# A change to a kernel

A Trainium2 kernel in raw Bass. Each change is traced through the code before it is run; then its result is given, and at the end why.

## The inputs

The reference program's inputs, by name, type and shape:

~~~text
x: float32 [64, 128, 256]
adj: float32 [64, 128, 128]
L0_gnn_Wq: float32 [256, 256]
L0_gnn_bq: float32 [256]
L0_gnn_Wk: float32 [256, 256]
L0_gnn_bk: float32 [256]
L0_gnn_Wv: float32 [256, 256]
L0_gnn_bv: float32 [256]
L0_gnn_Wo: float32 [256, 256]
L0_gnn_bo: float32 [256]
L0_gnn_g1: float32 [256]
L0_gnn_b1: float32 [256]
L0_gnn_g2: float32 [256]
L0_gnn_b2: float32 [256]
L0_gnn_Wf1: float32 [256, 1024]
L0_gnn_bf1: float32 [1024]
L0_gnn_Wf2: float32 [1024, 256]
L0_gnn_bf2: float32 [256]
L1_gnn_W1: float32 [256, 256]
L1_gnn_a_src1: float32 [8, 32]
L1_gnn_a_dst1: float32 [8, 32]
L1_gnn_g1: float32 [256]
L1_gnn_b1: float32 [256]
L1_gnn_W2: float32 [256, 256]
L1_gnn_a_src2: float32 [1, 256]
L1_gnn_a_dst2: float32 [1, 256]
L1_gnn_g2: float32 [256]
L1_gnn_b2: float32 [256]
~~~

## The kernel

This version passes the check below. Parts that the changes do not touch are left out, as marked.

~~~python
from contextlib import ExitStack
import concourse.bass as bass
from concourse import mybir
F32 = mybir.dt.float32
F32R = mybir.dt.float32r
ALU = mybir.AluOpType
ACT = mybir.ActivationFunctionType
AX = mybir.AxisListType.X
P = 128
D = 256
KT = D // P
G = 4
W4 = G * P
H = 8
HD = D // H
HA = HD + 1
FF = 4 * D
FT = FF // P
LOGIT_SCALE = HD ** -0.5
LOG_3_4 = -0.2876820724517809
EXP_LIMIT = 66.0
AVW = 96
ROWS = 40
TROW = 96
def wait_for(eng, sem, value):
    if isinstance(value, int) and value <= 0:
        return
    eng.wait_ge(sem, value)
def build(nc, x, adj, wq, bq, wk, bk, wv, bv, wo, bo, g1, b1, g2, b2, wf1, bf1, wf2, bf2,
          w1, as1, ad1, lg1, lb1, w2, as2, ad2, lg2, lb2, out):
    NG = x.shape[0]
    NC = NG // G
    assert x.shape[1:] == (P, D) and NC >= 4 and NC % 2 == 0
    ctx = ExitStack()
    with ctx:
        def sb(name, shape, dt=F32):
            return ctx.enter_context(nc.sbuf_tensor(name, shape, dt))
        def sem(name):
            return ctx.enter_context(nc.semaphore(name))
        def psum(name):
            return ctx.enter_context(nc.psum_tensor(name, [P, 512], F32))
        base_of_x = (nc.sbuf_base + 31) // 32 * 32
        x_all = sb("x_all", [P, NG * D])
        adj_in = [sb(f"adj_in{r}", [P, G, P]) for r in range(2)]
        ident = sb("ident", [P, P])
        neg_half = sb("neg_half", [P, G])
        zero_g = sb("zero_g", [P, G])
        eps_l0 = sb("eps_l0", [P, G])
        eps_l1 = sb("eps_l1", [P, G])
        whl = {}
        for name, kt, n in (("wq", KT, D), ("wk", KT, D), ("wv", KT, D), ("wf1", KT, FF),
                            ("wf2", FT, D), ("w1", KT, D), ("w2", KT, D), ("wst1", KT, P), ("wst2", KT, P)):
            whl[name] = [sb(f"{name}_{part}", [P, kt, n], F32R) for part in ("hi", "lo")]
        wo_sb = sb("wo_sb", [P, KT, D])
        bo_bc, bf2_bc, c1_bc, c2_bc = (sb(n, [P, D]) for n in ("bo_bc", "bf2_bc", "c1_bc", "c2_bc"))
        warm = sb("warm", [P, G])
        cols = sb("cols", [P, 40])
        bcol = sb("bcol", [P, 14])
        sel = sb("sel", [P, H, P], F32R)
# ... lines 60 to 65 stand in the diff
        mv = sb("mv", [P, G, 2])
        ve = sb("ve", [P, G])
        rstd = sb("rstd", [P, G])
        neg_mr = sb("neg_mr", [P, G])
        xn = sb("xn", [P, G, D])
        xh = sb("xh", [P, KT, W4], F32R)
        xl = sb("xl", [P, KT, W4], F32R)
        REGION = 58 * 1024
        base_of_region = (nc.sbuf_base + 31) // 32 * 32
        sb("region", [P, REGION // 4 + 8])
        def overlay(base, limit):
            at = [base]
            def alloc(name, shape, dt=F32):
                t = nc.alloc_sbuf_tensor_at(name, shape, dt, offset=at[0])
                n = 4
                for d in shape[1:]:
                    n *= d
                at[0] += (n + 31) // 32 * 32
                assert at[0] <= limit, name
# ... lines 85 to 95 left out
        wag = o("wag", [P, 2, 2, KT, H])
        wst = o("wst", [P, 2, KT, P])
        wc = o("wc", [P, 2, KT, ROWS])
        grp = o("grp", [ROWS, 16])
# ... lines 100 to 103 left out
        v_sb = [o(f"v{r}", [P, G * H * HA]) for r in range(2)]
# ... lines 105 to 119 left out
        hb = [o(f"hb{r}", [P, G * H * HA + AVW - HA]) for r in range(2)]
        bq_sb = [o(f"bqs{r}", [P, G, 24]) for r in range(2)]
        rp = [o(f"rp{r}", [P, W4], F32R) for r in range(2)]
        tmx = o("tmx", [24, G])
        tms = o("tms", [ROWS, G])
        u_sb = o("u_sb", [ROWS, W4])
        rb = o("rb", [P, W4])
        pp = [o(f"pp{r}", [P, G, P]) for r in range(2)]
        o_sb = o("o_sb", [P, G, H * HA])
# ... lines 129 to 131 left out
        F = [psum("F0"), psum("F1")]
        BK = ctx.enter_context(nc.psum_tensor("BK", [P, 6, 512], F32))
        LE = BK[:, 0:4, :].rearrange("p r (q n) -> p r q n", n=P)
        O_ps = BK[:, 4, 0:H * HA].rearrange("p (h c) -> p h c", c=HA)
        D_O = (3, 4, 5, 3)
        def head_out(bank, h):
            return BK[:, bank, h * HA:h * HA + AVW]
        def head_in(t, g, h):
            return t[:, (g * H + h) * HA:(g * H + h) * HA + AVW]
        AT_ps = BK[:, 4, 0:D]
        WO_ps = BK[:, 5, 0:D]
        w_in = [sem("w_in_qkvo"), sem("w_in_ff"), sem("w_in_l1"), sem("w_in_cols"), sem("w_in_rows")]
        s_ident = sem("s_ident")
        setup_dve = sem("setup_dve")
        setup_pe = sem("setup_pe")
        setup_act = sem("setup_act")
        setup_pool = sem("setup_pool")
        s_clear = sem("s_clear")
        x_in = [sem("x_in0"), sem("x_in1")]
        adj_ld = [sem("adj_ld0"), sem("adj_ld1")]
        ln_st, ln_mv, ln_ve, ln_rs, ln_xn, ln_t, ln_xh, ln_xl = (
            sem(n) for n in ("ln_st", "ln_mv", "ln_ve", "ln_rs", "ln_xn", "ln_t", "ln_xh", "ln_xl"))
        ln_mr = sem("ln_mr")
        ln_nm = sem("ln_nm")
        adj_t = sem("adj_t")
        sp_gates = sem("sp_gates")
        a_et, a_ft, a_qk, a_qkev, a_v, a_vev = (sem(n) for n in ("a_et", "a_ft", "a_qk", "a_qkev", "a_v", "a_vev"))
        a_l, a_nm, a_e, a_tt, a_pt, a_o, a_rs, a_ri, a_att, a_at, a_ac, a_wo, a_x = (
            sem(n) for n in ("a_l", "a_nm", "a_e", "a_tt", "a_pt", "a_o", "a_rs", "a_ri", "a_att", "a_at", "a_ac",
                             "a_wo", "a_x"))
        a_xb = sem("a_xb")
        b_xb = sem("b_xb")
        c_xb, d_xb = sem("c_xb"), sem("d_xb")
# ... lines 165 to 171 stand in the diff
        C_START, Y_START = 1, 16
        CA, CB, CC, CD = 0, NC, 2 * NC, 3 * NC
        EPS = {CA: eps_l0, CB: eps_l0, CC: eps_l1, CD: eps_l1}
        def nm_count(c, first):
            return c if first == CA else c - (CC - NC)
        def xs(i, g):
            return x_all[:, bass.ds((i * G + g) * D, D)]
        def chunks(eng, step, n=NC):
            for i in range(2):
                step(i, 0, i)
            with eng.Fori(1, n // 2 - 1) as t:
                step(t * 2, t, 0)
# ... lines 184 to 189 stand in the diff
        setup_at = {}
        block = ctx.enter_context(nc.Block())
        small_cols = [(b1, 0), (bq, 2), (bk, 4), (bv, 6), (g1, 8), (g2, 10), (b2, 12), (bf1, 14),
                      (lb1, 22), (lg1, 24), (lb2, 26), (lg2, 28)]
        @block.vector
        def _(dve):
            def stats(c, i, g):
                dve.bn_stats(st[:, g, :], xs(i, g)).then_inc(ln_st, 1)
            def aggr(c):
                for g in range(G):
                    dve.bn_aggr(mv[:, g, :], st[:, g, :]).then_inc(ln_mv, 1)
            def normalise(c, i, graphs=range(G)):
                dve.wait_ge(ln_rs, c + 1)
                wait_for(dve, ln_t, c * KT)
                for g in graphs:
                    dve.tensor_scalar(xn[:, g, :], xs(i, g), mv[:, g, 0:1], rstd[:, g:g + 1],
                                      ALU.subtract, ALU.mult).then_inc(ln_xn, 1)
            def ln_lo(c):
                for kt in range(KT):
                    dve.wait_ge(ln_xh, c * KT + kt + 1)
                    dve.tensor_tensor(xl[:, kt, :], F[kt][:], xh[:, kt, :].bitcast(F32), ALU.subtract).then_inc(ln_xl, 1)
            steps = [0]
            def done(ins):
                steps[0] += 1
                ins.then_inc(setup_dve, 1)
            def settle():
                dve.wait_ge(setup_dve, steps[0])
            def split(name, gain_at):
                hi, lo, w = whl[name][0], whl[name][1], stage[name]
                kts = w.shape[1]
                for kt in range(kts):
                    if gain_at is None:
                        done(dve.tensor_copy(hi[:, kt, :], w[:, kt, :]))
                    else:
                        done(dve.tensor_scalar(hi[:, kt, :], w[:, kt, :], cols[:, gain_at + kt:gain_at + kt + 1], None, ALU.mult))
                settle()
                for kt in range(kts):
                    if gain_at is None:
                        done(dve.tensor_tensor(lo[:, kt, :], w[:, kt, :], hi[:, kt, :].bitcast(F32), ALU.subtract))
                    else:
                        done(dve.scalar_tensor_tensor(out=lo[:, kt, :], in0=w[:, kt, :], scalar=cols[:, gain_at + kt:gain_at + kt + 1],
                                                      in1=hi[:, kt, :].bitcast(F32), op0=ALU.mult, op1=ALU.subtract))
            for n in range(2):
                done(dve.memset(wst[:, n], 0.0))
                done(dve.memset(wc[:, n], 0.0))
                done(dve.memset(wa[:, n], 0.0))
            done(dve.memset(exp_bias[:], LOG_3_4 - 1.0))
# ... lines 237 to 249 left out
            done(dve.tensor_tensor(bcol[:, 0:4], BK[:, 4, 0:4], cols[:, 2:6], ALU.add))
            done(dve.tensor_tensor(bv_col[:], BK[:, 4, 4:6], cols[:, 6:8], ALU.add))
            settle()
            done(dve.tensor_scalar(bcol[:, 0:2], bcol[:, 0:2], LOGIT_SCALE, None, ALU.mult))
            setup_at["projections"] = steps[0]
            def setup_rows():
                for n, b in enumerate((bv_col[:], cols[:, 22:24], cols[:, 26:28])):
                    done(dve.tensor_copy(b_wide[n][:], b.unsqueeze(2).to_broadcast([P, KT, P])))
                dve.wait_ge(s_ident, 6)
                done(dve.tensor_reduce(grp[:], ident[0:ROWS, :].rearrange("p (a b) -> p a b", b=8), AX, ALU.add))
                done(dve.tensor_tensor(sel[:], ident[:, 0:H].unsqueeze(2).to_broadcast([P, H, P]),
                                       ident[:, 32:32 + H].unsqueeze(2).to_broadcast([P, H, P]), ALU.add))
                done(dve.tensor_copy(sel_d[:], ident[:, 0:1].to_broadcast([P, P])))
                settle()
                done(dve.tensor_tensor(grp[:, 8:9], grp[:, 0:1], grp[:, 4:5], ALU.add))
                done(dve.tensor_tensor(grp[:, 9:10], grp[:, 1:2], grp[:, 2:3], ALU.add))
                settle()
                done(dve.tensor_tensor(sgn[:], grp[:, 8:9], grp[:, 9:10], ALU.subtract))
# ... lines 268 to 273 stand in the diff
                    w = stage[name]
                    for side in range(2):
                        settle()
                        done(dve.tensor_tensor(prod[:], w[:], a_bc[2 * layer + side][:].unsqueeze(1).to_broadcast([P, KT, D]), ALU.mult))
                        settle()
                        done(dve.tensor_reduce(wa[:, layer, side, :, 0:heads], prod[:].rearrange("p k (h d) -> p k h d", h=heads), AX, ALU.add))
                    settle()
                    for side in range(2):
# ... lines 282 to 289 stand in the diff
                    hi, lo = whl[f"wst{layer + 1}"]
                    done(dve.tensor_copy(hi[:], wst[:, layer]))
                    settle()
                    done(dve.tensor_tensor(lo[:], wst[:, layer], hi[:].bitcast(F32), ALU.subtract))
                setup_at["rows"] = steps[0]
            def setup_biases():
                dve.wait_ge(setup_pe, 2)
# ... lines 297 to 303 stand in the diff
            def a_ft_out(i, par):
                dve.wait_ge(a_et, i + 1)
                f = ft_sb[par][:].rearrange("p g n -> p (g n)")
                dve.scalar_tensor_tensor(out=f, in0=F[0][:], scalar=1.0 / 3.0, in1=f, op0=ALU.add, op1=ALU.mult).then_inc(a_ft, 1)
            def a_max(sp, half):
                if half == 0:
                    dve.wait_ge(a_l, sp + 1)
                dve.tensor_reduce(nmx[:, half * H:(half + 1) * H].rearrange("p (r q) -> p r q", r=2), LE[:, 2 * half:2 * half + 2],
                                  AX, ALU.max, negate=True).then_inc(a_nm, 1)
            def a_pt_out(sp, par, pp, r):
                dve.wait_ge(a_tt, sp * 4 + (r + 1))
                f = ft_sb[par][:, 2 * pp:2 * pp + 2, :].unsqueeze(2).to_broadcast([P, 2, KT, P])
                dve.tensor_tensor(pt_sb[pp][:, 4 * r:4 * r + 4, :].rearrange("p (g t) n -> p g t n", t=KT),
                                  LE[:, r].rearrange("p (g t) n -> p g t n", t=KT), f, ALU.mult).then_inc(a_pt, 1)
            def a_norm(s):
                dve.wait_ge(a_o, s + 1)
                dve.tensor_scalar(rsum[:], O_ps[:, :, HD], 1e-6, None, ALU.max).then_inc(a_rs, 1)
# ... lines 321 to 324 left out
                dve.tensor_tensor(att[:].rearrange("p (h d) -> p h d", d=HD), O_ps[:, :, 0:HD],
                                  rinv[:].unsqueeze(2).to_broadcast([P, H, HD]), ALU.mult).then_inc(a_att, 1)
            def a_resid(i, g, s):
                dve.wait_ge(a_wo, s + 1)
                dve.wait_ge(a_xb, i * G + g + 1)
                dve.tensor_tensor(xs(i, g), WO_ps, xs(i, g), ALU.add).then_inc(a_x, 1)
# ... lines 331 to 334 left out
                        dve.wait_ge(a_x, G)
                    elif par == 0:
                        dve.wait_ge(x_in[1], (half + 1) * 16)
                    else:
                        dve.wait_ge(x_in[0], (half + 2) * 16)
                for n in graphs:
                    stats(i + CA + 1, 0 if final else i + 1, n)
            def a_step(i, half, par):
                first, tail = (isinstance(i, int) and i == n for n in (0, NC))
                for pp in range(2):
                    s, sp = i * G + (2 * pp - G), i * 2 + (pp - 2)
                    back = not (isinstance(s, int) and s < 2)
                    old = not (isinstance(s, int) and s < 3)
                    if not first:
                        a_max(sp, 0)
                    if pp == 0:
# ... lines 351 to 367 stand in the diff
                        a_norm(s - 1)
                    if not first:
                        a_pt_out(sp, 1 - par, pp, 2)
                        a_pt_out(sp, 1 - par, pp, 3)
                    if pp == 0 and not tail:
                        a_stats(i, half, par, (2, 3))
                        dve.wait_ge(ln_st, (i + CA + 2) * G)
                    if back:
                        a_resid(*((i - 2, 2) if pp == 0 else (i - 1, 0)), s - 2)
                    if pp == 0 and not tail:
                        aggr(i + CA + 1)
                if first:
                    setup_biases()
            chunks(dve, a_step)
            a_step(NC, NC // 2, 0)
            a_norm(NG - 2)
            a_resid(NC - 1, 1, NG - 3)
            a_norm(NG - 1)
            a_resid(NC - 1, 2, NG - 2)
            a_resid(NC - 1, 3, NG - 1)
            def b_step(i, half, par):
# ... lines 389 to 394 left out
                    dve.tensor_tensor(gl[:, f, :], gf[f % 2][:], gh[:, f, :].bitcast(F32), ALU.subtract).then_inc(b_gl, 1)
                    if f == 0:
                        dve.wait_ge(*((b_x, G) if final else (a_x, (i + 2) * G)))
                    if f < 2:
                        stats(i + CB + 1, nxt, 2 * f)
                        stats(i + CB + 1, nxt, 2 * f + 1)
                    if f == 2:
                        aggr(i + CB + 1)
                    if f == 4:
                        normalise(i + CB + 1, nxt)
                ln_lo(i + CB + 1)
                for g in range(G):
                    dve.wait_ge(b_o, i * G + g + 1)
                    dve.wait_ge(b_xb, i * G + g + 1)
                    dve.tensor_tensor(xs(i, g), BK[:, 4 + g % 2, 0:D], xs(i, g), ALU.add).then_inc(b_x, 1)
            chunks(dve, b_step)
# ... lines 411 to 443 stand in the diff
                    dve.wait_ge(*((c_x, C_START + G) if final else (b_x, (i + 2) * G)))
                for g in graphs:
                    stats(i + CC + 1, 0 if final else i + 1, g)
            def rows_max_and_aggr(i, first):
                more = not (isinstance(i, int) and i == NC - 1 and first == CD)
                if more:
                    dve.wait_ge(ln_st, (i + first + 2) * G)
                rows_max(i + (first - CC))
                if more:
                    aggr(i + first + 1)
            def c1_front(i, par, h):
                if h == 1:
                    if not (isinstance(i, int) and i == 0):
                        ln_lo(i + CC)
                    next_stats(i, (0, 1))
                if h == 2:
                    next_stats(i, (2, 3))
                if h == 3:
                    rows_max_and_aggr(i, CC)
# ... lines 463 to 469 stand in the diff
            def c_scale(i, par, h):
                dve.wait_ge(c_bc, i * H + h + 1)
                dve.wait_ge(c_gt, i + 1)
                wait_for(dve, c_o, i * H + (h - 1))
                for g in range(G):
                    r = dve.scalar_tensor_tensor(out=pp[h % 2][:, g, :], in0=BK[:, h % 2, g * P:(g + 1) * P],
                                                 scalar=bq_sb[par][:, g, 16 + h:17 + h], in1=gt_sb[par][:, g, :],
                                                 op0=ALU.max, op1=ALU.mult)
                r.then_inc(c_pp, 1)
            def c_recip(i):
                dve.wait_ge(c_ev, i * G + G)
                wait_for(dve, c_att, i * G + C_START)
                dve.reciprocal(crec[:], o_sb[:].rearrange("p g (h c) -> p g h c", c=HA)[:, :, :, HD]).then_inc(c_rec, 1)
            def c1_step(i, half, par):
                back = not (isinstance(i, int) and i == 0)
                for h in range(H):
                    if back:
                        c_scale(i - 1, 1 - par, h)
                    c1_front(i, par, h)
                    if h == 1 and back and not (isinstance(i, int) and i == 1):
                        c_recip(i - 2)
            dve.wait_ge(b_x, NG)
            dve.memset(tms[:], 0.0).then_inc(c_zero, 1)
            dve.memset(rb[:], 0.0).then_inc(c_zero, 1)
            for r in range(2):
                dve.memset(hb[r][:, G * H * HA:], 0.0).then_inc(c_zero, 1)
                dve.memset(rp[r][:].bitcast(F32), 0.0).then_inc(c_zero, 1)
            dve.wait_ge(c_zero, 6)
            chunks(dve, c1_step)
            for h in range(H):
                c_scale(NC - 1, (NC - 1) % 2, h)
                if h == 0:
                    c_recip(NC - 2)
            c_recip(NC - 1)
            def d_scale(i, par):
                dve.wait_ge(d_bc, i + 1)
                dve.wait_ge(c_gt, i + NC + 1)
                wait_for(dve, d_o, i * G)
                for g in range(G):
                    dve.scalar_tensor_tensor(out=pp[0][:, g, :], in0=BK[:, 0, g * P:(g + 1) * P],
                                             scalar=bq_sb[par][:, g, 16:17], in1=gt_sb[par][:, g, :],
                                             op0=ALU.max, op1=ALU.mult).then_inc(d_pp, 1)
            def d_recip(i, g):
                dve.wait_ge(d_o, i * G + g + 1)
                dve.reciprocal(crec[:, g, 0:1], BK[:, D_O[g], D:D + 1]).then_inc(d_rec, 1)
            def d_norm(i, half, par, g):
                if g == 0:
                    dve.wait_ge(y_out[par], half * 16 + Y_START)
                dve.wait_ge(d_rec, i * G + g + 1)
                dve.wait_ge(d_xb, i * G + g + 1)
                dve.scalar_tensor_tensor(out=y_sb[par][:, g, :], in0=BK[:, D_O[g], 0:D], scalar=crec[:, g, 0:1],
                                         in1=xs(i, g), op0=ALU.mult, op1=ALU.add).then_inc(d_y, 1)
            def c2_step(i, half, par):
# ... lines 523 to 526 left out
                    d_scale(i - 1, 1 - par)
                if more:
                    for g in range(2 if back else 0, G):
                        if not back and g == 0:
                            dve.wait_ge(c_x, C_START + NG)
                        stats(i + CD + 1, i + 1, g)
                rows_max_and_aggr(i, CD)
                rows_exponent(i + NC, 1)
                for g in range(3):
                    if back:
                        d_recip(i - 1, g)
                prev = (i - 1, half - (1 - par), 1 - par)
                if more:
                    normalise(i + CD + 1, i + 1, (3,))
                if back:
                    d_norm(*prev, 0)
# ... lines 543 to 549 stand in the diff
                    d_recip(i - 1, 3)
                    d_norm(*prev, 3)
                if early:
                    stats(i + CD + 2, i + 2, 1)
            chunks(dve, c2_step)
            d_scale(NC - 1, 1)
            for g in range(G):
                d_recip(NC - 1, g)
                d_norm(NC - 1, NC // 2 - 1, 1, g)
        @block.sync
        def _(sp):
            def gate(sem, value):
                if isinstance(value, int) and value <= 0:
                    return
                sp.wait_ge(sem, value)
                sp.sem_inc(sp_gates, 1)
# ... lines 566 to 617 left out
        def _(pool):
# ... lines 619 to 630 left out
            def add_bias(i, first, bias, signal):
                for g in range(G):
                    pool.wait_ge(ln_xn, (i + first) * G + G)
                    pool.tensor_tensor(xs(i, g), xs(i, g), bias[:], ALU.add).then_inc(signal, 1)
            def setup_gains():
                pool.wait_ge(w_in[2], 32)
                pool.wait_ge(w_in[1], 32)
                for name, gain_at in FF_L1:
                    if gain_at is not None:
                        w = stage[name]
                        pool.tensor_tensor(scaled[name][:], w[:],
                                           cols[:, gain_at:gain_at + KT].unsqueeze(2).to_broadcast([P, KT, w.shape[2]]),
                                           ALU.mult).then_inc(setup_pool, 1)
# ... lines 644 to 650 left out
            def rstd_of(c, eps):
                pool.wait_ge(ln_mv, c * G + G)
                pool.tensor_tensor(ve[:], mv[:, :, 1], eps[:], ALU.add).then_inc(ln_ve, 1)
                pool.wait_ge(ln_ve, c + 1)
                pool.tensor_tensor(rstd[:], ve[:], neg_half[:], ALU.pow).then_inc(ln_rs, 1)
            def neg_mean_of(c, first):
                pool.wait_ge(ln_rs, c + 1)
                pool.tensor_tensor(ve[:], mv[:, :, 0], rstd[:], ALU.mult).then_inc(ln_mr, 1)
# ... lines 659 to 664 left out
            for first, last in ((CA, NC - 1), (CB, NC - 1), (CC, NC - 1), (CD, NC - 1)):
# ... lines 666 to 688 left out
                def rows_lo(e, par):
                    pool.wait_ge(c_rp, e + 1)
                    pool.tensor_tensor(rp[par][32:40, :], rb[32:40, :], rp[par][32:40, :].bitcast(F32), ALU.subtract).then_inc(c_lo, 1)
                    pool.wait_ge(c_lo, e + 1)
                def residual(i):
                    for g in range(G):
                        pool.wait_ge(c_rec, i + 1)
                        wait_for(pool, c_x, i * G + C_START)
                        pool.tensor_tensor(atc[:, g, :].rearrange("p (h d) -> p h d", d=HD),
                                           o_sb[:, g, :].rearrange("p (h c) -> p h c", c=HA)[:, :, 0:HD],
                                           crec[:, g, :].unsqueeze(2).to_broadcast([P, H, HD]), ALU.mult).then_inc(c_att, 1)
                    for g in range(G):
                        pool.wait_ge(c_xb, i * G + g + 1)
                        pool.wait_ge(c_att, i * G + g + 1 + C_START)
                        pool.tensor_tensor(xs(i, g), atc[:, g, :], xs(i, g), ALU.add).then_inc(c_x, 1)
# ... lines 704 to 708 left out
        def _(act):
            for vec, at in small_cols:
                n = vec.shape[0] // P
                with nc.allow_non_contiguous_dma("a vector as columns"):
                    act.dma_start(cols[:, at:at + n], vec.rearrange("(k p) -> p k", p=P)).then_inc(w_in[3], 16)
# ... lines 714 to 717 left out
            def setup_hi():
                act.wait_ge(setup_pool, 3)
                act.wait_ge(w_in[1], 32)
                for name, gain_at in FF_L1:
                    act.activation(whl[name][0][:], (stage if gain_at is None else scaled)[name][:], ACT.Copy).then_inc(setup_act, 1)
            def ln_hi(c):
                for kt in range(KT):
                    act.wait_ge(ln_t, c * KT + kt + 1)
                    act.activation(xh[:, kt, :], F[kt][:], ACT.Copy).then_inc(ln_xh, 1)
            def a_adj(i, par):
                act.wait_ge(adj_t, i + 1)
                act.activation(ft_sb[par][:].rearrange("p g n -> p (g n)"), F[0][:], ACT.Exp,
                               bias=exp_bias[:, 0:1], scale=2.0).then_inc(a_et, 1)
            def a_qk_out(i, par, n):
                dst = (q_sb, k_sb)[n // 2][par][:, n % 2, :]
                act.wait_ge(a_qk, i * 4 + n + 1)
                act.activation(dst, F[(n + 1) % 2][:], ACT.Identity, bias=bcol[:, n:n + 1],
                               scale=LOGIT_SCALE if n < 2 else 1.0).then_inc(a_qkev, 1)
            def a_v_out(i, par, n):
                act.wait_ge(a_v, i * 2 + n + 1)
                for e in range(2):
                    r = act.activation(v_sb[par][:, (2 * n + e) * H * HA:(2 * n + e + 1) * H * HA].rearrange("p (h c) -> p h c", c=HA)[:, :, 0:HD],
                                       F[1 - n][:, e * D:(e + 1) * D].rearrange("p (h c) -> p h c", c=HD), ACT.Copy)
                r.then_inc(a_vev, 1)
            def a_exps(sp, r):
                if r % 2 == 0:
                    act.wait_ge(a_nm, sp * 2 + (r // 2 + 1))
                for q in range(4):
                    j = 4 * r + q
                    e = act.activation(e_sb[:, j, :], LE[:, r, q, :], ACT.Exp, bias=nmx[:, j:j + 1], scale=1.0)
                e.then_inc(a_e, 1)
            def a_att_copy(s):
                act.wait_ge(a_at, s + 1)
                wait_for(act, a_wo, s)
                act.activation(att_t[:], AT_ps, ACT.Copy).then_inc(a_ac, 1)
            def normalise(i, first, graphs):
# ... lines 754 to 762 left out
                for g in graphs:
                    act.activation(xn[:, g, :], xs(nxt, g), ACT.Identity, scale=rstd[:, g:g + 1],
                                   bias=neg_mr[:, g:g + 1]).then_inc(ln_xn, 1)
# ... lines 766 to 814 left out
            def b_step(i, half, par):
                for f in range(FT):
                    act.wait_ge(b_h, i * FT + f + 1)
                    if f == 0:
                        wait_for(act, b_o, i * G)
                    wait_for(act, b_gl, i * FT + (f - 1))
                    act.activation(gf[f % 2][:], BK[:, f % 4, :], ACT.Gelu, bias=bcol[:, 6 + f:7 + f])
                    act.activation(gh[:, f, :], BK[:, f % 4, :], ACT.Gelu, bias=bcol[:, 6 + f:7 + f]).then_inc(b_gh, 1)
                ln_hi(i + CB + 1)
            act.activation(warm[:], zero_g[:], ACT.Gelu)
            act.wait_ge(a_x, NG)
            chunks(act, b_step)
            act.activation(warm[:], zero_g[:], ACT.Exp)
            def c_front(i, par, first):
                c = i + first
                if not (isinstance(c, int) and c == CC):
                    ln_hi(c)
                if first == CD and not (isinstance(i, int) and i == 0):
                    d_hb(i - 1, 1 - par, 1)
# ... lines 834 to 852 stand in the diff
                act.wait_ge(c_h, e * 2 + 1 + n)
                for g in range(2 * n, 2 * n + 2):
                    r = act.activation(hb[par][:, g * (D + 1):g * (D + 1) + D],
                                       BK[:, 1 + n, (g % 2) * D:(g % 2 + 1) * D],
                                       ACT.Copy, scale=bq_sb[par][:, g, 8:9])
                r.then_inc(c_hb, 1)
            act.wait_ge(c_zero, 6)
            def c_out_copy(i):
                wait_for(act, c_att, i * G + C_START)
                for g in range(G):
                    act.wait_ge(c_o, (i + 1) * H)
                    act.activation(o_sb[:, g, :], BK[:, 2 + g, 0:H * HA], ACT.Copy).then_inc(c_ev, 1)
            def c1_step(i, half, par):
                if not (isinstance(i, int) and i < 2):
                    c_out_copy(i - 2)
                c_front(i, par, CC)
# ... lines 869 to 877 left out
        def _(pe):
# ... lines 879 to 882 left out
            def wide(dst, name, at):
                hi, lo = whl[name]
                for kt in range(KT):
                    r = three(dst, hi[:, kt, at:at + P], lo[:, kt, at:at + P], xh[:, kt, :], xl[:, kt, :], kt == 0, kt == KT - 1)
# ... lines 887 to 895 left out
            def ln_turn(c):
                pe.wait_ge(ln_xn, c * G + G)
                for kt in range(KT):
                    for g in range(G):
                        r = pe.transpose(F[kt][:, g * P:(g + 1) * P], xn[:, g, kt * P:(kt + 1) * P], ident[:])
                    r.then_inc(ln_t, 1)
            def bias_column(w, m, width, b_at, rows, col):
                for kt in range(KT):
                    r = pe.matmul(BK[0:rows, 4, col:col + 1], w[:, kt, m:m + width], cols[:, b_at + kt:b_at + kt + 1],
# ... lines 905 to 912 left out
            def setup_biases():
# ... lines 914 to 918 left out
                for layer, b_at in ((0, 22), (1, 26)):
                    bias_column(wc[:, layer], 0, ROWS, b_at, ROWS, 14 + layer)
                for n, (dst, name) in enumerate(((BK[:, 3, 0:D], "wo"), (BK[:, 5, 0:D], "w1"), (BK[:, 5, D:2 * D], "w2"))):
# ... lines 922 to 926 left out
            def a_proj(i, n):
                wait_for(pe, *(((ln_xl, (i + CA) * KT + 2)), (a_ft, i + 1), (a_qkev, i * 4 + 1), (a_qkev, i * 4 + 2))[n])
                wide(F[(n + 1) % 2][:], ("wq", "wk")[n // 2], (n % 2) * P).then_inc(a_qk, 1)
            def a_vproj(i, g):
                n, e = g // 2, g % 2
                pe.wait_ge(a_qkev, i * 4 + 3 + n)
                r = tall(F[1 - n][:, e * D:(e + 1) * D], "wv", g, e == 0)
                if e == 1:
                    r.then_inc(a_v, 1)
            def adj_turn(c, half, par, first):
# ... lines 937 to 939 left out
                for g in range(G):
                    r = pe.transpose(F[0][:, g * P:(g + 1) * P], adj_in[par][:, g, :], ident[:])
                r.then_inc(adj_t, 1)
            def a_logits(sp, i, par, pp):
                pe.wait_ge(a_qkev, i * 4 + 4)
                wait_for(pe, a_pt, sp * 4)
                for g in range(2):
                    n = slice((2 * pp + g) * P, (2 * pp + g + 1) * P)
                    for t in range(KT):
                        for r in range(4):
                            rows = slice(r * HD, (r + 1) * HD)
                            m = pe.matmul(LE[:, r, 2 * g + t, :], q_sb[par][rows, t, n], k_sb[par][rows, t, n],
                                          start=True, stop=True, tile_position=(r * HD, 0))
# ... lines 953 to 958 left out
            def a_av(s, sp, i, par, pp, g):
# ... lines 960 to 962 left out
                for h in range(H):
                    j, at = 4 * (h % 4) + 2 * g + h // 4, ((2 * pp + g) * H + h) * HA
                    for c in range(4):
                        rows = slice(c * HD, (c + 1) * HD)
                        m = pe.matmul(O_ps[rows, h, :], pt_sb[pp][:, j, rows], v_sb[par][:, at:at + HA],
                                      start=True, stop=True, tile_position=(0, c * HD))
# ... lines 969 to 980 left out
            def a_step(i, half, par):
                first, tail = (isinstance(i, int) and i == n for n in (0, NC))
                for pp in range(2):
                    s, sp = i * G + (2 * pp - G), i * 2 + (pp - 2)
                    back = not (isinstance(s, int) and s < 2)
                    old = not (isinstance(s, int) and s < 3)
# ... lines 987 to 996 left out
                    if old:
# ... lines 998 to 1046 left out
            def b_step(i, half, par):
                pe.wait_ge(ln_xl, (i + CB) * KT + 2)
                for f in range(FT):
                    wait_for(pe, b_gh, i * FT + (f - 3))
                    wide(BK[:, f % 4, :], "wf1", f * P).then_inc(b_h, 1)
                ln_turn(i + CB + 1)
                hi, lo = whl["wf2"]
                for g in range(G):
                    dst = BK[:, 4 + g % 2, 0:D]
                    n = slice(g * P, (g + 1) * P)
                    wait_for(pe, b_x, i * G + (g - 1))
                    for f in range(FT):
                        pe.wait_ge(b_gl, i * FT + f + 1)
                        pe.matmul(dst, gh[:, f, n], hi[:, f, :], start=(f == 0), stop=False)
                        pe.matmul(dst, gl[:, f, n], hi[:, f, :], start=False, stop=False)
                        r = pe.matmul(dst, gh[:, f, n], lo[:, f, :], start=False, stop=(f == FT - 1))
                    r.then_inc(b_o, 1)
            pe.wait_ge(a_x, NG)
            pe.wait_ge(setup_act, setup_act_steps)
            pe.wait_ge(setup_pool, setup_pool_steps)
            chunks(pe, b_step)
            def c_turn(i, first):
                c, e = i + first, i + (first - CC)
                if isinstance(c, int) and c == CC:
                    return
# ... lines 1072 to 1078 stand in the diff
                hi, lo = whl[("wst1", "wst2")[(first - CC) // NC]]
                r = three(F[1][:], hi[:, kt, :], lo[:, kt, :], xh[:, kt, :], xl[:, kt, :], kt == 0, kt == KT - 1)
                if kt == KT - 1:
                    r.then_inc(c_st_done, 1)
            def c_b_turn(i, first):
                pe.wait_ge(c_rb, i + (first - CC) + 1)
                for g in range(G):
                    r = pe.transpose(F[1][:, g * P:(g + 1) * P], rb[:, g * P:(g + 1) * P], ident[:])
                r.then_inc(c_bqt, 1)
            def c1_front(i, half, par, h):
                if h == 0:
                    c_turn(i, CC)
                if h == 1:
                    adj_turn(i + CC, half, par, CC)
                    c_st(i, CC, 0)
                if h == 2:
                    c_st(i, CC, 1)
                if h == 3:
                    pe.wait_ge(c_gt, i + 1)
# ... lines 1098 to 1104 stand in the diff
                        r.then_inc(c_h, 1)
            def c_bcast(i, par, h):
                pe.wait_ge(c_rp, i + 1)
                pe.wait_ge(c_lo, i + 1)
                wait_for(pe, c_pp, i * H + (h - 1))
                pe.matmul(BK[:, h % 2, :], sel[:, h, :], rp[par][:], start=True, stop=True).then_inc(c_bc, 1)
            def c_av(i, par, h):
                pe.wait_ge(c_pp, i * H + h + 1)
                if h == 0:
                    pe.wait_ge(c_hb, i * 2 + 2)
                    pe.wait_ge(c_one, i + 1)
                for g in range(G):
                    if h == 0:
                        wait_for(pe, c_ev, i * G + (g - G + 1))
                    for c in range(4):
                        rows = slice(c * HD, (c + 1) * HD)
                        r = pe.matmul(BK[rows, 2 + g, h * HA:(h + 1) * HA], pp[h % 2][:, g, rows],
                                      hb[par][:, (g * H + h) * HA:(g * H + h + 1) * HA],
                                      start=True, stop=True, tile_position=(0, c * HD))
# ... lines 1124 to 1141 left out
            def d_bcast(i):
                pe.wait_ge(c_rb, i + NC + 1)
                wait_for(pe, d_pp, i * G)
                pe.matmul(BK[:, 0, :], sel_d[:], rb[:], start=True, stop=True).then_inc(d_bc, 1)
            def d_av(i, par, g):
                if g == 0:
                    pe.wait_ge(c_hb, (i + NC) * 2 + 2)
                    pe.wait_ge(c_one, i + NC + 1)
# ... lines 1150 to 1154 left out
                pe.matmul(BK[:, D_O[g], 0:D + 1], pp[0][:, g, :], hb[par][:, g * (D + 1):(g + 1) * (D + 1)],
                          start=True, stop=True).then_inc(d_o, 1)
            def d_h(i, g):
                r = tall(BK[:, 1 + g // 2, (g % 2) * D:(g % 2 + 1) * D], "w2", g, g % 2 == 0)
                if g % 2 == 1:
                    r.then_inc(c_h, 1)
            def c2_step(i, half, par):
# ... lines 1162 to 1171 left out
                wait_for(pe, c_hb, (i + NC) * 2)
# ... lines 1173 to 1202 left out
~~~

## The check

Each version is built for the chip and then run in the instruction-level simulator with its race detector on. The run must end, and the outputs must be finite and agree with the reference within bounds. A version can fail by a data race, a semaphore race, a deadlock, NaN or inf, wrong values, a read of memory that it has not written, or a refusal by the build. The simulator fills memory that was never written with NaN and refuses most reads of bytes that still belong to an earlier tile.

## Change 1, to the kernel above

~~~diff
--- before.py
+++ after.py
@@ -60,6 +60,7 @@
         sel_d = sb("sel_d", [P, P])
         sgn = sb("sgn", [ROWS, 1])
         scl = sb("scl", [ROWS, 1])
+        msc = sb("msc", [ROWS, 1])
         cb = [sb(f"cb{n}", [ROWS, 1]) for n in range(2)]
         exp_bias = sb("exp_bias", [P, 1])
         st = sb("st", [P, G, 6])
@@ -165,7 +166,7 @@
         b_h, b_gh, b_gl, b_o, b_x = (sem(n) for n in ("b_h", "b_gh", "b_gl", "b_o", "b_x"))
         c_gt, c_st_done, c_rows, c_rb, c_bqt, c_bq, c_h, c_hb, c_one, c_zero = (
             sem(n) for n in ("c_gt", "c_st_done", "c_rows", "c_rb", "c_bqt", "c_bq", "c_h", "c_hb", "c_one", "c_zero"))
-        c_rp, c_lo = sem("c_rp"), sem("c_lo")
+        c_rp, c_lo, c_tms = sem("c_rp"), sem("c_lo"), sem("c_tms")
         c_bc, c_pp, c_o, c_ev, c_rec, c_att, c_x = (sem(n) for n in ("c_bc", "c_pp", "c_o", "c_ev", "c_rec", "c_att", "c_x"))
         d_bc, d_pp, d_o, d_rec, d_y = (sem(n) for n in ("d_bc", "d_pp", "d_o", "d_rec", "d_y"))
         y_out = [sem("y_out0"), sem("y_out1")]
@@ -184,6 +185,10 @@
                 step(t * 2 + 1, t, 1)
             for i in range(n - 2, n):
                 step(i, n // 2 - 1, i % 2)
+        def hb_view(par, layer):
+            if layer == 0:
+                return hb[par][:, 0:G * H * HA].rearrange("p (g h c) -> p g h c", g=G, h=H)
+            return hb[par][:, 0:G * (D + 1)].rearrange("p (g h c) -> p g h c", g=G, h=1)
         FF_L1 = (("wf1", 10), ("wf2", None), ("w1", 24), ("w2", 28))
         setup_act_steps = len(FF_L1)
         setup_pool_steps = 2 * len(FF_L1) - 1
@@ -268,6 +273,8 @@
                 done(dve.tensor_tensor(grp[:, 10:11], grp[:, 8:9], grp[:, 2:3], ALU.subtract))
                 settle()
                 done(dve.scalar_tensor_tensor(out=scl[:], in0=grp[:, 10:11], scalar=0.8, in1=grp[:, 1:2], op0=ALU.mult, op1=ALU.add))
+                settle()
+                done(dve.tensor_tensor(msc[:], sgn[:], scl[:], ALU.mult))
                 dve.wait_ge(w_in[2], 32)
                 dve.wait_ge(w_in[4], 16 * 6)
                 for layer, (name, heads, gain_at) in enumerate((("w1", H, 24), ("w2", 1, 28))):
@@ -282,8 +289,9 @@
                         done(dve.tensor_tensor(wag[:, layer, side], wa[:, layer, side],
                                                cols[:, gain_at:gain_at + KT].unsqueeze(2).to_broadcast([P, KT, H]), ALU.mult))
                     settle()
-                    for at, side in ((0, 0), (8, 1), (16, 1), (32, 0), (TROW, 1), (TROW + 8, 1), (TROW + 16, 1)):
-                        done(dve.tensor_copy(wst[:, layer, :, at:at + H], wag[:, layer, side]))
+                    for at, side, factor in ((0, 0, 0.8), (8, 1, 1.0), (16, 1, -0.8), (32, 0, 0.8),
+                                             (TROW, 1, 1.0), (TROW + 8, 1, 1.0), (TROW + 16, 1, 1.0)):
+                        done(dve.tensor_scalar(wst[:, layer, :, at:at + H], wag[:, layer, side], factor, None, ALU.mult))
                     for at in (0, 32):
                         done(dve.tensor_tensor(wc[:, layer, :, at:at + H], wa[:, layer, 0], wa[:, layer, 1], ALU.add))
                     settle()
@@ -297,7 +305,7 @@
                 done(dve.tensor_tensor(bo_bc[:], BK[:, 3, 0:D], bo_bc[:], ALU.add))
                 done(dve.tensor_tensor(bcol[:, 6:14], BK[:, 4, 6:14], cols[:, 14:22], ALU.add))
                 for n in range(2):
-                    done(dve.tensor_copy(cb[n][:], BK[0:ROWS, 4, 14 + n:15 + n]))
+                    done(dve.tensor_tensor(cb[n][:], BK[0:ROWS, 4, 14 + n:15 + n], scl[:], ALU.mult))
                 done(dve.tensor_copy(c1_bc[:], BK[:, 5, 0:D]))
                 done(dve.tensor_copy(c2_bc[:], BK[:, 5, D:2 * D]))
                 setup_at["all"] = steps[0]
@@ -351,17 +359,18 @@
                         ln_lo(i + CA)
                     if not first:
                         a_max(sp, 1)
-                        a_pt_out(sp, 1 - par, pp, 0)
                     if back:
                         a_norm(s - 2)
+                    if old:
+                        a_resid(*((i - 2, 1) if pp == 0 else (i - 2, 3)), s - 3)
+                    if not first:
+                        a_pt_out(sp, 1 - par, pp, 0)
                     if pp == 0 and not tail:
                         a_ft_out(i, par)
                         if first:
                             setup_rows()
                     if not first:
                         a_pt_out(sp, 1 - par, pp, 1)
-                    if old:
-                        a_resid(*((i - 2, 1) if pp == 0 else (i - 2, 3)), s - 3)
                     if pp == 0 and not tail:
                         a_stats(i, half, par, (0, 1))
                     if back:
@@ -411,33 +420,18 @@
             def rows_max(e):
                 dve.wait_ge(c_st_done, e + 1)
                 dve.tensor_reduce(tmx[:], F[1][TROW:TROW + 24, :].rearrange("p (g n) -> p g n", n=P), AX, ALU.max).then_inc(c_rows, 1)
-                dve.wait_ge(c_rows, e * 5 + 1)
-                dve.tensor_scalar(tms[0:24, :], tmx[:], sgn[0:24, 0:1], None, ALU.mult).then_inc(c_rows, 1)
-                dve.tensor_copy(tms[32:40, :], tmx[0:8, :]).then_inc(c_rows, 1)
             def rows_exponent(e, layer):
-                dve.wait_ge(c_rows, e * 5 + 3)
-                dve.scalar_tensor_tensor(out=u_sb[:].rearrange("p (g n) -> p g n", n=P),
-                                         in0=F[1][0:ROWS, :].rearrange("p (g n) -> p g n", n=P), scalar=cb[layer][:, 0:1],
-                                         in1=tms[:].unsqueeze(2).to_broadcast([ROWS, G, P]), op0=ALU.add, op1=ALU.add).then_inc(c_rows, 1)
-                dve.wait_ge(c_rows, e * 5 + 4)
-                dve.tensor_scalar(u_sb[:], u_sb[:], scl[:, 0:1], EXP_LIMIT, ALU.mult, ALU.min).then_inc(c_rows, 1)
-            def hb_view(par, layer):
-                if layer == 0:
-                    return hb[par][:, 0:G * H * HA].rearrange("p (g h c) -> p g h c", g=G, h=H)
-                return hb[par][:, 0:G * (D + 1)].rearrange("p (g h c) -> p g h c", g=G, h=1)
-            def bq_out(e, par, layer):
-                heads = (H, 1)[layer]
-                dve.wait_ge(c_bqt, e + 1)
-                dve.tensor_copy(bq_sb[par][:], F[1][:].rearrange("p (g c) -> p g c", c=P)[:, :, 0:24]).then_inc(c_bq, 1)
-                dve.wait_ge(c_bq, e + 1)
-                dve.tensor_copy(hb_view(par, layer)[:, :, :, D // heads], bq_sb[par][:, :, 8:8 + heads]).then_inc(c_one, 1)
+                dve.wait_ge(c_tms, e + 1)
+                for g in range(G):
+                    r = dve.tensor_scalar(u_sb[:, g * P:(g + 1) * P], F[1][0:ROWS, g * P:(g + 1) * P], tms[:, g:g + 1], EXP_LIMIT,
+                                          ALU.add, ALU.min)
+                r.then_inc(c_rows, 1)
             def hb_out(e, par, n):
                 dve.wait_ge(c_h, e * 2 + n + 1)
-                for g in range(2 * n, 2 * n + 2):
-                    r = dve.tensor_tensor(hb_view(par, 0)[:, g, :, 0:HD],
-                                          F[n][:, (g % 2) * D:(g % 2 + 1) * D].rearrange("p (h d) -> p h d", h=H),
-                                          bq_sb[par][:, g, 8:8 + H].unsqueeze(2).to_broadcast([P, H, HD]), ALU.mult)
-                r.then_inc(c_hb, 1)
+                dve.tensor_tensor(hb_view(par, 0)[:, 2 * n:2 * n + 2, :, 0:HD],
+                                  F[n][:].rearrange("p (g h d) -> p g h d", g=2, h=H),
+                                  bq_sb[par][:, 2 * n:2 * n + 2, 8:8 + H].unsqueeze(3).to_broadcast([P, 2, H, HD]),
+                                  ALU.mult).then_inc(c_hb, 1)
             def next_stats(i, graphs):
                 final = isinstance(i, int) and i == NC - 1
                 if graphs[0] == 0:
@@ -463,7 +457,7 @@
                 if h == 4:
                     rows_exponent(i, 0)
                 if h == 6:
-                    bq_out(i, par, 0)
+                    dve.wait_ge(c_bq, i + 1)
                     hb_out(i, par, 0)
                 if h == 7:
                     hb_out(i, par, 1)
@@ -543,7 +537,6 @@
                 early = not (isinstance(i, int) and i >= NC - 2)
                 if early:
                     stats(i + CD + 2, i + 2, 0)
-                bq_out(i + NC, par, 1)
                 if back:
                     d_norm(*prev, 1)
                     d_norm(*prev, 2)
@@ -834,19 +827,34 @@
                 act.wait_ge(adj_t, c - NC + 1)
                 act.activation(gt_sb[par][:].rearrange("p g n -> p (g n)"), F[0][:], ACT.Exp).then_inc(c_gt, 1)
                 if first == CC:
-                    act.wait_ge(c_rows, i * 5 + 5)
+                    rows_shift(i, 0)
+                    act.wait_ge(c_rows, i * 2 + 2)
                     wait_for(act, c_lo, i)
                     act.activation(rb[0:ROWS, :], u_sb[:], ACT.Exp).then_inc(c_rb, 1)
                     act.activation(rp[par][0:ROWS, :], u_sb[:], ACT.Exp).then_inc(c_rp, 1)
+                    bq_out(i, par, 0)
                     normalise(i, CC, range(G))
                 else:
-                    act.wait_ge(c_rows, (i + NC) * 5 + 5)
+                    rows_shift(i + NC, 1)
+                    act.wait_ge(c_rows, (i + NC) * 2 + 2)
                     if isinstance(i, int) and i == 0:
                         act.wait_ge(c_lo, NC)
                     else:
                         act.wait_ge(d_bc, i)
                     act.activation(rb[0:ROWS, :], u_sb[:], ACT.Exp).then_inc(c_rb, 1)
                     normalise(i, CD, (0, 1, 2))
+                    bq_out(i + NC, par, 1)
+            def rows_shift(e, layer):
+                act.wait_ge(c_rows, e * 2 + 1)
+                act.activation(tms[0:24, :], tmx[:], ACT.Identity, bias=cb[layer][0:24, 0:1], scale=msc[0:24, 0:1])
+                act.activation(tms[32:40, :], tmx[0:8, :], ACT.Identity, bias=cb[layer][0:8, 0:1],
+                               scale=msc[0:8, 0:1]).then_inc(c_tms, 1)
+            def bq_out(e, par, layer):
+                heads = (H, 1)[layer]
+                act.wait_ge(c_bqt, e + 1)
+                row = F[1][:].rearrange("p (g c) -> p g c", c=P)
+                act.activation(bq_sb[par][:], row[:, :, 0:24], ACT.Copy).then_inc(c_bq, 1)
+                act.activation(hb_view(par, layer)[:, :, :, D // heads], row[:, :, 8:8 + heads], ACT.Copy).then_inc(c_one, 1)
             def d_hb(i, par, n):
                 e = i + NC
                 act.wait_ge(c_bq, e + 1)
@@ -1072,7 +1080,7 @@
                 if first == CC or isinstance(i, int) and i == 0:
                     wait_for(pe, c_hb, e * 2)
                 else:
-                    pe.wait_ge(c_bq, e)
+                    pe.wait_ge(c_one, e)
                 ln_turn(c)
             def c_st(i, first, kt):
                 pe.wait_ge(ln_xl, (i + first) * KT + 2)
@@ -1098,7 +1106,7 @@
                 if h == 5:
                     c_b_turn(i, CC)
                 if h == 6:
-                    pe.wait_ge(c_bq, i + 1)
+                    pe.wait_ge(c_one, i + 1)
                 for g in {3: (0,), 4: (1,), 6: (2, 3)}.get(h, ()):
                     r = tall(F[g // 2][:, (g % 2) * D:(g % 2 + 1) * D], "w1", g, g % 2 == 0)
                     if g % 2 == 1:
~~~

### Trace

1. Hunks in order.
 - New SBUF column `msc` [ROWS,1].
 - New semaphore `c_tms`.
 - `hb_view` moves to the outer scope.
 - Setup: one `settle()` and `msc = sgn*scl`.
 - The seven `wst` copies become multiplies by 0.8, 1.0 or -0.8.
 - `cb` is multiplied by `scl`.
 - `a_step` on Vector: `a_norm(s - 2)` and the `s - 3` residual move ahead of `a_pt_out(..., 0)`.
 - `rows_max` keeps only the reduce; `rows_exponent` becomes four `tensor_scalar` with `tms`; `bq_out` leaves Vector; `hb_out` becomes one instruction.
 - In c1, h == 6 gets `dve.wait_ge(c_bq, i + 1)`. In c2, `bq_out(i + NC, par, 1)` is removed with no wait in its place.
 - Scalar gains `rows_shift` and `bq_out`; `c_rows` counts go from 5 to 2 per e.
 - PE waits `c_one` instead of `c_bq` in two places.

2. Arithmetic. `grp` holds group indicators of eight rows. `scl` is 0.8, 1, -0.8, 0, 0.8 for groups 0 to 4; `sgn` is 1, -1, -1, 0, 1. So `msc` is 0.8, -1, 0.8, 0, 0.8. The old exponent was (st + cb + sgn*tmx)*scl. The new one is scl*st + (msc*tmx + scl*cb), and the wst factors 0.8, 1.0, -0.8 and 0.8 at 32 match. The TROW columns stay at 1.0, so tmx is unchanged.
 Rows 32..39 use `cb[0:8]`: `wc` gets the same columns at 0 and 32, and both scales are 0.8. Rows 24..31 of tms keep the zero of `dve.memset(tms[:], 0.0)`. Values agree.

3. Setup order. `scl` is settled before `msc`, and later settles precede `setup_biases`, which reads `scl`. `cb` takes one PSUM and one SBUF input, which is legal. Step numbers come from `steps[0]`, so `setup_at` follows. Scalar reads `msc` and `cb` only after `act.wait_ge(a_x, NG)`, whose increments follow them on Vector.

4. `c_rows`, e = 0: reduce gives 1, `rows_shift` waits 1, `c_tms` = 1, Vector waits 1, the last `tensor_scalar` gives `c_rows` 2, Scalar waits 2. For e = 1 the values are 3, 2, 4; for e = 2NC-1 they are 4NC-1, 2NC, 4NC. No other increment can meet those waits.
 Could `tmx` be overwritten early? `rows_max(e+1)` follows `rows_exponent(e)`, which waited `c_tms`. `u_sb` of e+1 is written after `c_tms` e+2, which Scalar raises after its two exps of e; the Trainium skill calls the Scalar queue strict FIFO, and the `a_exps` loop signals on its last instruction in the same way. Tms against the memset: `act.wait_ge(c_zero, 6)` closes it.

5. A-phase reorder. Does `a_resid(s - 3)` now wait on something that needs `a_pt_out(sp, r=0)`? `att` of s-3 was written by `a_norm(s - 3)` in the previous half step, so its data needs no current pt. The PE and Scalar order in that step is left out. `a_x` still rises in the same graph order. No cycle is shown.

6. Layer one, `bq_out` on Scalar. Step i: PE at h = 5 waits `c_rb`, transposes into F[1] and raises `c_bqt`; Scalar copies to `bq_sb[par]` and to the ones column of hb. PE at h = 6 waits `c_one` i+1, which covers both reads, before `tall` writes F[1]. Does anything before PE h = 5 need Scalar's later `normalise(i, CC)`? `c_bcast(i-1)` needs `c_rp`, `c_lo`, `c_pp` of i-1 or earlier heads; `c_ev` of i-2 comes first in the Scalar step. No cycle.
 Reuse of `bq_sb[par]`: the last reader is `c_scale(i-2)`, then `c_pp`, then PE `c_av`, then PE `c_b_turn(i)`, then `c_bqt`. Ordered.
 Vector `hb_out` reads `bq_sb` after the new `c_bq` wait. It may overlap Scalar's ones write, but columns 0..31 and column 32 of each head are disjoint bytes. The new 4-D operand has three free dims, like `a_pt_out`.

7. Layer two, readers of `bq_sb[par]`. Scalar's `d_hb` waits `c_bq` e+1. Vector's `d_scale(i, par)` reads `bq_sb[par][:, g, 16:17]` and waits only `d_bc` i+1, `c_gt` i+NC+1 and `d_o` i*G. Vector used to write those bytes itself and wait `c_bq` on the way to the removed `c_one` write. What orders Scalar's write with this read now?
 - `c_gt` comes from the head of `c_front`, before `bq_out`.
 - `d_bc` comes from `d_bcast(i)`, which waits `c_rb` i+NC+1. Scalar raises that before `rows_shift`'s later `bq_out` can run at all, since `bq_out` needs `c_bqt`, which needs `c_rb`.
 - `d_o` ≥ i*G is about `d_av(i-1)`, which needed `c_one` i+NC, one step old.

8. In-loop trips, i = 1..NC-1: `d_scale(i-1)` in step i. PE `c_turn(i)` waits `c_one` e = i+NC, which covers `bq_out(i-1+NC)`, and if `d_bcast(i-1)` comes after it the read is ordered. The place is left out, as are the Vector lines before `d_scale` where an `ln_lo` could wait on `ln_xh`, raised by Scalar after that `bq_out`. These trips may well be covered.

9. Last trip: after `chunks(dve, c2_step)` comes `d_scale(NC - 1, 1)`. There is no next `c_turn` and no next `ln_lo`. For i = NC-1 in the loop Vector waits `c_tms` 2NC (before `bq_out`), then `d_recip` and `d_norm` of NC-2: `d_o`, `d_rec`, `d_xb`, `y_out`, all of the previous chunk. Then `d_bc` ≥ NC, `c_gt` ≥ 2NC, `d_o` ≥ (NC-1)*G.
 On PE, `d_av(NC-1)` is the printed wait for `c_one` 2NC, yet it consumes `pp[0]`, so it follows `d_scale`. `c_b_turn` only signals towards Scalar. PE's tail is left out, but no printed wait carries `c_bq` 2NC or `c_one` 2NC to Vector. So Scalar's write of `bq_sb[1]` and Vector's read of it have no edge. By timing the copy probably lands first, so values may be right while the pair stays unordered.

10. Remaining places. Layer-two reuse of `bq_sb[par]` by Scalar against `d_scale(i-2)`: `d_pp`, then `d_av(i-2)` on PE, then `c_b_turn(i)`, `c_bqt`; ordered if `d_av` stands before it. F[1] against the next `c_turn`: closed by `c_one`. `d_hb` reading `bq_sb` on the same engine: closed by its `c_bq` wait.

11. Weighing. Arithmetic, counts and layer one hold. The one fault found is the dropped wait in c2: the last `d_scale` reads `bq_sb[1]` with nothing ordering it after Scalar's copy. It is independent of schedule for a happens-before detector. The remaining doubt is the unseen PE tail and the unseen PE order of the a phase. The forecast is a data race on `bq_sb`.

Verdict before the run: it fails with a data race (chance of passing: 27 in 100).

### Result

The version failed with a data race.

~~~text
RaceCondition: Single-core race (core 0)
READ(bqs1_98) without proper synchronization with prior op WRITE(bqs1_98) which is Activation instruction #1633, but this READ is only synchronized with Activation instructions through #1632.
Prior Instruction I-5363 : ACT Activation wait:S[c_bqt]>=32 out=[dt.float32@bqs1_98_set:[[96, 128], [1, 96]]] in=[dt.float32@F1_set:[[512, 128], [128, 4], [1, 24]], 0, 1, 0] func=ActivationFunctionType.Copy  update:S[c_bq]++1
Current Instruction I-2561 : DVE TensorScalarPtr wait:S[d_o]>=60 out=[dt.float32@pp0_105_set:[[512, 128], [1, 128]]] in=[dt.float32@BK_set:[[3072, 128], [1, 128]], dt.float32@bqs1_98_set+16:[[96, 128], [1, 1]], dt.float32@gt1_94_set:[[512, 128], [1, 128]]] op0=AluOpType.max reverse0=False op1=AluOpType.mult reverse1=False apply_transpose=False is_tensor_scalar_addr=False is_scalar_tensor_tensor=True is_tensor_tensor_scan=False negate_second_output=False  update:S[d_pp]++1
~~~

## Trying a fix

Step 9 found this: READ I-2561, `d_scale(NC - 1, 1)` waiting `d_o` 60, lacks an edge from WRITE I-5363, Scalar's `bq_out` copy waiting `c_bqt` 32. Vector is synchronized only through Activation #1632, not #1633. `d_scale` must wait for that copy's `c_bq`; this covers every trip.

~~~diff
--- before.py
+++ after.py
@@ -498,4 +498,5 @@
             def d_scale(i, par):
                 dve.wait_ge(d_bc, i + 1)
+                dve.wait_ge(c_bq, i + NC + 1)
                 dve.wait_ge(c_gt, i + NC + 1)
                 wait_for(dve, d_o, i * G)
~~~

`bq_out(i + NC)` raises `c_bq` to i + NC + 1, which is 32 on the last trip, so the read follows the copy. The copy is issued one Scalar step earlier and needs nothing after this `d_scale` on Vector, so no new cycle shows; later increments come from the same queue. Layer one already waits for `c_bq` in `c1_front`. The left-out PE tail, or a second race that this one hid, remains a modest risk. Chance of passing: 88 in 100.

The patched version passed the check.

The passing run confirms that the wait on `c_bq` closes the race and that no second failure lay behind it in the simulator; the patched version was not run on a chip. It cures the fault and keeps all of change 1, giving up only the freedom of `d_scale` to start before the copy ends. The forecast's "needs nothing after this `d_scale` on Vector" rests partly on left-out lines.

## Why change 1 failed

The deciding rule is on the Trainium skill's architecture page: engines run in parallel and synchronise only through semaphores. In the passing kernel Vector wrote `bq_sb` itself and waited `c_bq` on its own copy before the read. Change 1 gave layer one a replacement wait at h == 6 and layer two none. A chip could read the stale scalar column; whether its timing would show it is not run.

The trace in hindsight. The forecast was right. Steps 7 and 9 decided it, and they hold: step 7 asked what orders Scalar's write with the read, and step 9 placed the gap at the last trip, on `bq_sb[1]`. Step 8 rested on left-out lines for the in-loop trips; the message names only the last trip, which fits its guess that the earlier ones are covered. Steps 5 and 10 also lean on left-out PE order; the pass of the patched version settles those for the simulator only. Step 9's remark that the copy "probably lands first" is a guess, not run on a chip. Step 4's "two exps of e" is true of layer one only: layer two has one exp, into `rb`, and the order that step 4 draws from the queue is the same.

To carry over. When a producer moves to another engine and a block with its wait is removed, check that every remaining reader is still ordered after the producer, by a wait of its own or through another engine's waits, and trace the last trip after the loop too, where no next iteration can supply the order indirectly.
